# A change to a kernel

A Trainium2 kernel in Tile. Each change is traced through the code before it is run; then its result is given, and at the end why.

## The inputs

From the reference program:

~~~python
kernel_name = 'mk_prb_d2_jaxref_r8_3d2618'
~~~

The reference program's inputs, by name, type and shape:

~~~text
L0_attn_x: float32 [16, 512, 128]
L0_attn_wq_w: float32 [128, 128]
L0_attn_wk_w: float32 [128, 128]
L0_attn_wv_w: float32 [128, 128]
L0_attn_q_norm_w: float32 [128]
L0_attn_k_norm_w: float32 [128]
L0_attn_alpha_w: float32 [1, 8192]
L0_attn_theta_w: float32 [1, 8192]
L0_attn_eta_w: float32 [1, 8192]
L0_attn_mem_w0: float32 [256, 128]
L0_attn_mem_w1: float32 [128, 256]
L0_attn_mem_ln_w: float32 [128]
L0_ffn_conv_w: float32 [128, 128, 3]
L0_ffn_conv_b: float32 [128]
L0_ffn_wqkv: float32 [384, 128]
L0_ffn_bqkv: float32 [384]
L0_ffn_wo: float32 [128, 128]
L0_ffn_bo: float32 [128]
L0_ffn_ln1_g: float32 [128]
L0_ffn_ln1_b: float32 [128]
L0_ffn_gate_w: float32 [128, 8]
L0_ffn_gate_b: float32 [8]
L0_ffn_w1: float32 [8, 128, 512]
L0_ffn_b1: float32 [8, 512]
L0_ffn_w2: float32 [8, 512, 128]
L0_ffn_b2: float32 [8, 128]
L0_ffn_ln2_g: float32 [128]
L0_ffn_ln2_b: float32 [128]
L1_attn_Wqkv_w: float32 [384, 128]
L1_attn_Wqkv_b: float32 [384]
L1_attn_conv_w: float32 [128, 128, 3]
L1_attn_conv_b: float32 [128]
L1_attn_out_w: float32 [128, 128]
L1_attn_out_b: float32 [128]
L1_ffn_gate_weight: float32 [32, 128]
L1_ffn_gate_up_proj: float32 [32, 192, 128]
L1_ffn_down_proj: float32 [32, 128, 96]
~~~

## The kernel

This version passes the check below. Parts that the changes do not touch are left out, as marked.

~~~python
from contextlib import ExitStack
import numpy as np
import concourse.bass as bass
import concourse.tile as tile
from concourse import mybir
from concourse._compat import with_exitstack
F32 = mybir.dt.float32
I32 = mybir.dt.int32
FR = mybir.dt.float32r
BF = mybir.dt.bfloat16
AF = mybir.ActivationFunctionType
ALU = mybir.AluOpType
AX = mybir.AxisListType
P = 128
B, S, D = 16, 512, 128
N = B * S
TB = S // P
CHUNK = 64
NC = S // CHUNK
INTER = 256
HEADS, DH = 16, 8
NG = 4
NT8, NH = 8, 4
EXP0, DFF = 8, 512
EXP1, FF1, TOPK = 32, 96, 8
NTILE = N // P
BASE_LR = 0.01
TURN = 2750
ARRAY = 860
SCALE = 1.0 / float(np.sqrt(DH))
BIG = 3.0e38
XW = D + EXP1
ROWSA = ["qn", "kn", "mln"]
ROWS0 = ["g1", "b1n", "bv0", "bo0"]
ROWSB = ["g2", "b2n", "bv1", "bo1"]
COLS = {"cb0": 0, "bq0": 1, "bk0": 2, "bq1": 3, "bk1": 4, "cb1": 5, "iota": 6, "fb": 7}
NCOLS = 7 + EXP0 * 4
CONST = {"ident": 128, "ones": 128}
CONST0 = {"selp": 128, "mjc": 64, "mc": 8, "w3": 192}
CONST1 = {"tri": 128, "caus": 512, "eoff": 32}
PA = {"wq": 128, "wk": 128, "wv": 128, "mem": 512, "w1T": 256}
PB = {"cw": 384, "wq": 128, "wk": 128, "wv": 128, "wo": 128}
PD = {"wq": 128, "wk": 128, "wv": 128, "cw": 384, "wo": 128, "gw": 32}
def offsets(table):
    out, at = {}, 0
    for name, width in table.items():
        out[name] = (at, at + width)
        at += width
    return out, at
class Pack:
    def __init__(self, t, table):
        self.t, (self.at, _) = t, offsets(table)
    def __call__(self, name):
        lo, hi = self.at[name]
        return self.t[:, lo:hi]
def bc(ap, axis, n):
    u = ap.unsqueeze(axis)
    shape = list(u.shape)
    shape[axis] = n
    return u.to_broadcast(shape)
@with_exitstack
def network(ctx: ExitStack, tc: tile.TileContext, a, out):
    nc = tc.nc
    PSUM = bass.MemoryType.PSUM
    const = ctx.enter_context(tc.tile_pool(name="const", bufs=1))
    dram = ctx.enter_context(tc.tile_pool(name="dram", bufs=1, space=bass.MemoryType.DRAM))
    sm = ctx.enter_context(tc.tile_pool(name="sm", bufs=4))
    acc = dram.tile([N + P, D], F32, name="acc")
    ao = dram.tile([B, P, TB, D], F32, name="ao")
    x1d = dram.tile([2, B, P, S], F32, name="x1d")
    xw = dram.tile([N, XW], F32, name="xw")
    xt = dram.tile([2, B, P, S], F32, name="xt")
    ctab = dram.tile([EXP1 * NTILE, P], F32, name="ctab")
    zrow = dram.tile([2, NH, S], F32, name="zrow")
    rowd = {
        n: [dram.tile([NT8, 2, 32, S], F32, name=f"{n}{i}") for i in range(3)]
        for n in ("rq0", "rk0", "rq1", "rk1", "r2")
    }
    topd = [dram.tile([TB * 16, P], F32, name=f"top{i}") for i in range(4)]
# ... lines 80 to 84 left out
    def load(pool, name, shape):
        t = pool.tile(shape, F32, bufs=1, name="sb_" + name)
        nc.sync.dma_start(t, a[name])
        return t
    def load_rows(pool, name, names):
        t = pool.tile([P, len(names) * D], F32, bufs=1, name="sb_" + name)
        nc.sync.dma_start(t, a[name].partition_broadcast(P))
        return {n: t[:, i * D : (i + 1) * D] for i, n in enumerate(names)}
    C = Pack(load(const, "const", [P, sum(CONST.values())]), CONST)
# ... lines 94 to 97 left out
    gates0 = [const.tile([P, P], F32, name=f"pr{i}") for i in range(2)]
    for t in gates0:
        nc.gpsimd.memset(t, 0.0)
    nhalf = const.tile([P, 8], F32, name="nhalf")
    nc.gpsimd.memset(nhalf, -0.5)
    phalf = const.tile([P, 1], F32, name="phalf")
    nc.gpsimd.memset(phalf, 0.5)
    totT = const.tile([EXP1, NTILE], F32, name="totT")
    row = load_rows(const, "rowsC", ["gb"])
    def col(name, i=0):
        k = COLS[name] + i
        return cols[:, k : k + 1]
    pools, done, locks, clock, newest, cleared, held, read, cell = {}, {}, set(), [0], [None], [None], [0], [0], []
    lent = set()
    def mark(*m):
        done[m] = clock[0]
    def after(*marks, lag=0):
        while not all(m in done and clock[0] >= done[m] + lag for m in marks):
            yield
    def acquire(name):
        while name in locks:
            yield
        locks.add(name)
    def take(free, got):
        while not free:
            yield
        got.append(free.pop(0))
    def room():
        while held[0] >= pools["work"]:
            yield
    def hold(name):
        held[0] += 1
        return work(name)
    def drop():
        read[0] += 1
    def work(name):
        return pools["ps"].tile([P, 512], F32, tag="bank", bufs=5, name=name)
    def toks(ap):
        return ap.rearrange("p (t d) -> p t d", d=P)
    def flat(ap):
        return ap.rearrange("p t d -> p (t d)")
    load_ns, look_ns, array_ns, at_ffn = [0.0], [0.0], [0.0], [-9]
    def mm(o, lhsT, rhs, start=True, stop=True):
        n = int(np.prod(rhs.shape[1:]))
        if lhsT.dtype == FR:
            load_ns[0] += 0.5 * (0.45 * n + 105)
        else:
            t = 0.42 * n if lhsT.shape[-1] == 32 and n >= P else 2 * max(0.834 * n, 110)
            load_ns[0] += t
            array_ns[0] += t
        nc.tensor.matmul(o, lhsT=lhsT, rhs=rhs, start=start, stop=stop)
    def fill():
        n = int((ARRAY - array_ns[0]) / 1.67) // P * P
        if clock[0] - at_ffn[0] > 2 and n > 0 and held[0] < pools["work"]:
            o = work("fill")
            nc.tensor.matmul(o[:, 0:n], lhsT=ident, rhs=cell[0][:, 0:n], start=True, stop=True)
        array_ns[0] = 0.0
    def rsqrt(dst, src, scale, eps, n):
        t = sm.tile([P, n], F32, tag="rs_t", name="rs_t")
        nc.gpsimd.tensor_scalar(t, src, scale, eps, ALU.mult, ALU.add)
        nc.gpsimd.tensor_tensor(dst, t, nhalf[:, :n], ALU.pow)
    def moments(src, out):
        st = sm.tile([P, TB, 6], F32, tag="ln_st", name="ln_st")
        mv = sm.tile([P, TB, 2], F32, tag="ln_mv", name="ln_mv")
        rs = sm.tile([P, TB], F32, tag="ln_rs", name="ln_rs")
        for t in range(TB):
            nc.vector.bn_stats(st[:, t, :], src[:, t, :])
            nc.vector.bn_aggr(mv[:, t, :], st[:, t, :])
            if t == 1:
                yield
        rsqrt(rs, mv[:, :, 1], 1.0, 1e-5, TB)
        out.append((mv, rs))
        yield
    def layernorm(dst, src, gain=None, shift=None, on=None):
# ... lines 172 to 174 left out
        for t in range(TB):
# ... lines 176 to 178 left out
            if t % 2 == 1:
                yield
        if gain is not None:
            nc.gpsimd.tensor_tensor(dst, dst, bc(gain, 1, TB), ALU.mult)
            yield
            nc.gpsimd.tensor_tensor(dst, dst, bc(shift, 1, TB), ALU.add)
            yield
    def turn4(src, name="tp"):
        tp = work(name)
        for t in range(4):
            nc.tensor.transpose(tp[:, t * P : (t + 1) * P], src(t), ident)
        load_ns[0] += 600
        array_ns[0] += 600
        return tp
    def transpose_tokens(dst, src):
        nc.scalar.copy(dst, turn4(lambda t: src[:, t, :]))
    def rms_rows(dst, y, n, pool):
        ss = sm.tile([P, n], F32, tag="ss", name="ss")
        for t in range(n):
            sq = pool.tile([P, D], F32, tag="junk", name="sq")
            nc.scalar.activation(sq, y[:, t, :], AF.Square, accum_out=ss[:, t : t + 1])
        rsqrt(dst, ss, 1.0 / D, 1e-6, n)
    def ends(stage, name):
        yield from stage
        mark(*name)
    def idle(n):
        for _ in range(n):
            yield
    class Turns:
        def __init__(self, stages):
            self.stages, self.live, self.turn = stages, [], 0
        def run(self, until=None):
            while (self.stages or self.live) and (until is None or not until()):
                self.live += [x[1:] for x in self.stages if x[0] <= self.turn]
                self.stages = [x for x in self.stages if x[0] > self.turn]
                self.live.sort(key=lambda x: x[0])
                newest[0] = cleared[0] = None
                step = lambda x: next(x[1], StopIteration) is not StopIteration
                left = [x for x in self.live if x[0] == 0 and step(x)]
                with ExitStack() as behind:
                    if newest[0] is not None:
                        behind.enter_context(tc.issue_after(newest[0].ins))
                    left += [x for x in self.live if x[0] == 1 and step(x)]
                    if cleared[0] is not None:
                        behind.enter_context(tc.issue_after(cleared[0].ins))
                    left += [x for x in self.live if x[0] > 1 and step(x)]
                self.live = left
                self.turn += 1
                fill()
                held[0] -= read[0]
                read[0] = 0
                load_ns[0] = look_ns[0] = 0.0
                locks.discard("values")
                clock[0] = self.turn
    def padded_values(pool, i):
        vp = pool.tile([P, TB, HEADS, 32], F32, bufs=1, name=f"vp{i}")
        return ready_values(vp)
    def ready_values(vp):
        nc.gpsimd.memset(vp, 0.0)
        for j in range(2):
            nc.gpsimd.memset(
                vp.rearrange("p t (b j) x -> p (t b) j x", j=2)[:, :, j, 16 * j + DH : 16 * j + DH + 1], 1.0
            )
        free_values.append(vp)
        yield
    def split_rows(p, bias, order, dst):
        yield from acquire("split")
        hi = att.tile([P, S], FR, tag="hi", bufs=1, name="hi")
        lo = att.tile([P, S], FR, tag="lo", bufs=1, name="lo")
# ... lines 248 to 251 left out
        at = dst.rearrange("t r (d j) s -> j (t r d) s", j=4)
# ... lines 253 to 256 left out
    def project_values(w, bias, src, vp):
# ... lines 258 to 265 left out
        for j in range(2):
            nc.vector.tensor_tensor(
                v[:, :, :, j, 16 * j : 16 * j + DH], src[:, :, :, j, :], bc(b8[:, :, j, :], 1, TB), ALU.add
            )
        drop()
        yield
    def widths(causal):
        for i in range(TB):
            n = S if not causal else S - i * P
            per = {S: 1, 3 * P: 1, 2 * P: 2, P: 4}[n]
            for t in range(0, NH, per):
                yield i, n, per, t
    def rows_in(slot, c, src_q, src_k):
        q, kx, _ = slot
        for r in range(2):
            for dst, src in ((q, src_q), (kx, src_k)):
                nc.sync.dma_start(
                    dst[64 * r : 64 * r + 32, :, :].bitcast(F32),
                    src[NH * c : NH * c + NH, r].rearrange("t x s -> x t s"),
                )
            nc.sync.dma_start(q[64 * r + 32 : 64 * r + 34, :, :].bitcast(F32), zrow)
    def largest(slot, causal):
        q, k, at = slot
        yield from acquire("p1")
        nm = att.tile([P, TB, 2, NH], F32, tag="nm", bufs=2, name="nm")
        for i, n, per, t in widths(causal):
            qt = TB - 1 - i
            look_ns[0] = {S: 2050, 3 * P: 1800, 2 * P: 2450, P: 3000}[n] if causal else 1750
            sv = [work("s1")[:, 0 : per * n].rearrange("p (i n) -> p i n", i=per) for r in range(2)]
            for u in range(per):
                for r in range(2):
                    rr = slice(64 * r, 64 * r + 64)
                    mm(sv[r][:, u, :], q[rr, t + u, qt * P : (qt + 1) * P], k[rr, t + u, :n])
            for r in range(2):
                if causal and per == 1:
                    newest[0] = nc.vector.tensor_tensor_reduce(
                        out=sv[r][:, 0, :], in0=sv[r][:, 0, :], in1=row["caus"][:, S - n :], scale=1.0, scalar=-BIG,
# ... lines 303 to 305 left out
                if causal:
                    dg = sv[r][:, :, n - P : n]
                    nc.vector.tensor_tensor(dg, dg, bc(row["caus"][:, S - P :], 1, per), ALU.add)
                newest[0] = nc.vector.tensor_reduce(nm[:, qt, r, t : t + per], sv[r], AX.X, ALU.max)
            yield
        locks.remove("p1")
        padded = maxima.pop(0)
        maxima.append(padded)
        mp = padded[:, 0 : TB * 16].rearrange("p (t r i x) -> p t r i x", t=TB, r=2, i=2)
        nc.vector.tensor_scalar(mp[:, :, :, 0, :].bitcast(FR), nm, -1.0, None, ALU.mult)
# ... lines 316 to 319 left out
        yield from room()
        tp = work("tpm")
        nc.tensor.transpose(tp[:, 0:P], padded, ident)
        m = att.tile([TB * 16, P], FR, tag="m", bufs=1, name="m")
        nc.scalar.copy(m, tp[0 : TB * 16, 0:P])
        nc.sync.dma_start(at, m.bitcast(F32))
        at = at.rearrange("(a r i t) s -> r i t a s", r=2, i=2, t=NH)
        for r in range(2):
            rows = q[64 * r + 32 : 64 * r + 34, :, :].bitcast(F32)
            nc.sync.dma_start(rows.rearrange("i t (a s) -> i t a s", s=P), at[r])
        yield
    def weighted(slot, vp, c, causal, cn, name):
        q, k, _ = slot
        yield from acquire("p2")
        cnv = cn.rearrange("p t (a c j d) -> p (t a) c j d", c=2, j=2, d=DH)
        old, last = [], []
        got = []
        def values(heads):
            for head in heads:
                kt, n, t, r, e = head
                lent.discard(id(head))
                g = 2 * (t % 2) + r
                j = t // 2
                mm(
                    got[0][32 * g : 32 * g + 32, S - n :], vp[:, kt, 4 * g + 2 * c + j, :], e,
                    start=(kt == 0 and j == 0), stop=(kt == TB - 1 and j == 1),
                )
            if kt == TB - 1 and t == NH - 1:
                cs = att.tile([P, S], F32, tag="cs", bufs=1, name="cs")
                nc.scalar.copy(cs, got[0])
                locks.remove("ctx")
                last.append(cs)
        def tail(least):
            if not got and "ctx" not in locks:
                locks.add("ctx")
                got.append(pools["ps"].tile([P, 512], F32, tag="ctx", bufs=1, name="pc"))
            if got and len(old) >= least:
                locks.add("values")
                for _ in range(min(len(old) // 4, 2)):
                    values([old.pop(0) for _ in range(4)])
        for i, (kt, n, per, t) in enumerate(widths(causal)):
            while len(old) >= pools["heads"] and not got and "ctx" in locks:
                yield
            s = pools["ps"].tile([P, 2, 512], F32, tag="p2", bufs=pools["p2"], name="s2")
            sv = s[:, :, 0 : per * n].rearrange("p r (i n) -> p r i n", i=per)
            for u in range(per):
                for r in range(2):
                    rr = slice(64 * r, 64 * r + 64)
                    mm(sv[:, r, u, :], k[rr, t + u, kt * P : (kt + 1) * P], q[rr, t + u, S - n :])
            tail(pools["heads"])
            pool = pools["weights"][i % len(pools["weights"])]
            e = pool.tile([P, 2, 512], F32, tag="e", bufs=3, name="e")
            nc.scalar.activation(e[:, :, 0 : per * n], s[:, :, 0 : per * n], AF.Exp, scale=SCALE)
            ev = e[:, :, 0 : per * n].rearrange("p r (i n) -> p r i n", i=per)
            if causal:
                for r in range(2):
                    cleared[0] = nc.gpsimd.affine_select(
                        out=ev[:, r, :, 0:P], in_=ev[:, r, :, 0:P], pattern=[[0, per], [1, P]],
                        compare_op=ALU.is_ge, fill=0.0, base=0, channel_multiplier=-1,
                    )
            for u in range(per):
                for r in range(2):
                    old.append((kt, n, t + u, r, ev[:, r, u, :]))
                    if pool is pools["mid"]:
                        lent.add(id(old[-1]))
            yield
        locks.remove("p2")
        free_slots.append(slot)
        turns.stages.append((turns.turn, 2, ends(summed(old, tail, last, c, cnv), name)))
    def summed(old, tail, last, c, cnv):
        while old:
            tail(4)
            yield
        cs, = last
        yield from room()
        held[0] += 1
        tp = turn4(lambda t: cs[:, t * P : (t + 1) * P], "tpc")
        yield
        tv = tp.rearrange("p (b j x) -> p b j x", j=2, x=16)
        rec = sm.tile([P, TB * NG, 2], F32, tag="rec", name="rec")
        nc.vector.reciprocal(rec, tv[:, :, :, DH])
        nc.vector.tensor_tensor(cnv[:, :, c], tv[:, :, :, 0:DH], bc(rec, 3, DH), ALU.mult)
        drop()
        yield
    def conv(o, w, src):
        mm(o, w(1), src, stop=False)
        mm(o[:, 1:S], w(0), src[:, 0 : S - 1], start=False, stop=False)
        mm(o[:, 0 : S - 1], w(2), src[:, 1:S], start=False)
    credit, fetched = [0.0], {}
    def fetch1(w1, w2, e):
        w1[e] = ff.tile([P, DFF], F32, tag="ew1", bufs=2, name="ew1")
        nc.sync.dma_start(w1[e], a["ew1"][:, e, :])
    def fetch2(w1, w2, e):
        w2[e] = ff.tile([P, 4, D], F32, tag="ew2", bufs=2, name="ew2")
        nc.sync.dma_start(w2[e], a["ew2"][:, e])
    def fetch0(b):
        x1T = ff.tile([P, S], F32, tag="x1T", bufs=1, name="x1T")
        nc.sync.dma_start(x1T, x1d[1, b])
        fetched[b] = x1T, {}, {}
        fetch1(*fetched[b][1:], 0)
        fetch2(*fetched[b][1:], 0)
    def ffn(b):
        yield from after(("x1", b))
        ac = ff.tile([P, TB, D], F32, tag="x1", bufs=1, name="ac")
# ... lines 424 to 430 left out
        prT = ff.tile([P, P], F32, tag="y", bufs=2, name="prT")
        def gate():
# ... lines 433 to 437 left out
            mx = sm.tile([P, TB], F32, tag="mx", name="mx")
            nc.vector.tensor_tensor(pr, pgt, bc(row["gb"][:, 0:EXP0], 1, TB), ALU.add)
            drop()
            nc.vector.tensor_reduce(mx, pr, AX.X, ALU.max)
            nc.vector.tensor_tensor(pr, pr, bc(mx, 2, EXP0), ALU.subtract)
            yield
            nc.scalar.activation(pr, pr, AF.Exp)
            yield
            sp = sm.tile([P, TB], F32, tag="sp", name="sp")
            nc.vector.tensor_reduce(sp, pr, AX.X, ALU.add)
            nc.vector.reciprocal(sp, sp)
            nc.vector.tensor_tensor(pr, pr, bc(sp, 2, EXP0), ALU.mult)
            yield
            yield from room()
            ptp = work("ptp")
            nc.tensor.transpose(ptp[:, 0:P], padded, ident)
            nc.scalar.copy(prT, ptp[:, 0:P])
            yield from idle(2)
            yield from room()
            pb2 = work("pb2")
            mm(pb2, prT, eb2)
            y = ff.tile([P, TB, D], F32, tag="y", bufs=2, name="y")
# ... lines 460 to 463 left out
        def first(i):
            e, f = divmod(i, 4)
            if e + 1 < EXP0 and f < 2:
                (fetch1, fetch2)[f](w1, w2, e + 1)
            ph = work("phe")
            mm(ph, w1[e][:, f * P : (f + 1) * P], x1T)
            hs[i] = ff.tile([P, S], F32, tag="hTe", bufs=3, name="hTe")
            nc.scalar.activation(hs[i], ph, AF.Relu, bias=col("fb", i))
            if i == n - 1 and ("x1", b + 1) in done:
                fetch0(b + 1)
        def second(i):
# ... lines 475 to 478 left out
            for t in range(TB):
                nc.tensor.matmul(
                    pye[0][:, t, :], lhsT=h[:, t * P : (t + 1) * P], rhs=w2[e][:, f, :],
                    start=(f == 0 and t == 0), stop=(f == 3), skip_group_check=True,
                )
            if f == 3:
                y = ff.tile([P, TB, D], F32, tag="y", bufs=2, name="y")
# ... lines 486 to 490 left out
        for i in range(1, n):
            units += [(first, i), (second, i - 1)]
        units.append((second, n - 1))
        gating, at = gate(), 0
        while at < len(units):
            at_ffn[0] = clock[0]
            credit[0] = min(credit[0] + TURN - load_ns[0], 4000)
            more = int(max(credit[0] + 500, 0) // 1000)
            if pools["pairs"]:
                more = more // 2 * 2 if "values" not in locks or more > 3 else 0
            if credit[0] > -2000:
                more = max(more, int((look_ns[0] - load_ns[0] - 400) / 1000 + 0.7))
            for fn, u in units[at : at + more]:
                if held[0] >= pools["work"] - (fn is second and u % 4 == 0):
                    break
                fn(u)
                at += 1
                credit[0] -= 1000
            next(gating, None)
            yield
        yield
        nc.sync.dma_start(x1d[0, b], flat(ac))
        mark("ffn", b)
        yield
    ORDERED = {mybir.EngineType.PE}
    NT = B // 2
    main = ExitStack()
    att = main.enter_context(tc.tile_pool(name="att", bufs=1))
    early = main.enter_context(ExitStack())
    fa = early.enter_context(tc.tile_pool(name="fa", bufs=2, side="right"))
    ff = main.enter_context(tc.tile_pool(name="ff", bufs=1))
    ps = main.enter_context(tc.tile_pool(name="psum", bufs=1, space=PSUM))
    pools.update(ps=ps, p2=1, work=3, weights=[att], mid=None, heads=4, pairs=True)
    Wt = Pack(load(fa, "pb", [P, sum(PB.values())]), PB)
    cell.append(Wt.t)
    row.update(load_rows(fa, "rows0", ROWS0))
    free_slots, free_values = [], []
    def score_slot(pool, i, on):
        q = pool.tile([P, NH, S], FR, bufs=1, name=f"qx{i}")
        k = pool.tile([P, NH, S], FR, bufs=1, name=f"kx{i}")
        return ready_slot((q, k, topd[i]), on)
    def ready_slot(slot, on):
        for t, value in zip(slot, (0.0, 1.0)):
            on.memset(t.bitcast(F32), value)
            yield
        free_slots.append(slot)
    fresh = [score_slot(att, i, (nc.gpsimd, nc.vector, nc.gpsimd)[i]) for i in range(3)]
    fresh += [padded_values(att, i) for i in range(2)]
    maxima = [att.tile([P, P], F32, bufs=1, name=f"mp{i}") for i in range(2)]
    for t in maxima:
        nc.gpsimd.memset(t, 0.0)
    th = const.tile([P, NT, NC], F32, name="th")
    gates = const.tile([P, 2, NC], F32, name="gates")
    beta = const.tile([P, NC], F32, name="beta")
    eta = gates[:, 1, :]
    main.enter_context(tc.manual_schedule(engines=ORDERED))
    def logistic(ap):
        nc.vector.tensor_scalar(ap, ap, 0.5, 0.5, ALU.mult, ALU.add)
    def norm0(p0):
        zero = p0.tile([P, D], F32, bufs=1, name="zero")
        nc.gpsimd.memset(zero, 0.0)
        nc.sync.dma_start(acc[N : N + P, :], zero)
        nc.sync.dma_start(zrow.rearrange("i t (a s) -> (i t a) s", s=P), zero[0 : 8 * NH, :])
        C0 = Pack(load(p0, "const0", [P, sum(CONST0.values())]), CONST0)
        xnT = p0.tile([P, N], F32, bufs=1, name="xnT")
        live["xnT"] = xnT
        def one(b):
            xb = p0.tile([P, TB, D], F32, tag="xb", bufs=8, name="xb")
            with ExitStack() as first:
                if b < 4:
                    first.enter_context(tc.high_priority())
                nc.sync.dma_start(xb, x_b[b])
            yield from layernorm(xb, xb, on=(nc.vector,) if b < 4 else (nc.vector, nc.gpsimd))
            yield from room()
            transpose_tokens(xnT[:, b * S : (b + 1) * S], xb)
            nc.sync.dma_start(xt[0, b], xnT[:, b * S : (b + 1) * S])
            mark("xn", b)
            yield
        yield from side(*[one(b) for b in range(B)])
        x_bct = xnT.rearrange("p (bc t) -> p bc t", t=CHUNK)
        w3 = C0("w3").rearrange("p (t g) -> p t g", g=3)
        yield from room()
# ... lines 573 to 577 left out
        gT = p0.tile([3, P], F32, bufs=1, name="gT")
# ... lines 579 to 581 left out
        yield from room()
        pgt = work("pg3")[:, 0:3]
        nc.tensor.transpose(pgt, gT, ident[0:3, 0:3])
        g3 = p0.tile([P, 3], F32, bufs=1, name="g3")
        nc.vector.tensor_copy(g3, pgt)
        gr = p0.tile([P, 80], F32, bufs=1, name="gr")
# ... lines 588 to 591 left out
        yield from room()
        pg2 = work("pg2")
        mm(pg2[:, 0:64], C0("selp"), gr[:, 0:64])
        mm(pg2[:, 64:80], ones, gr[:, 64:80])
# ... lines 596 to 604 left out
    def silu_half(dst, lhs, w):
        yield from room()
        p = hold("pj")
        for t in range(4):
            mm(p[:, t * D : (t + 1) * D], lhs(t), w)
        nc.scalar.activation(dst, p, AF.Tanh)
        yield
        nc.vector.scalar_tensor_tensor(dst, dst, 1.0, p, ALU.add, ALU.mult)
        drop()
        yield
    def side(*parts):
        going, parts = [], list(parts)
        while parts or going:
            if parts:
                going.append(parts.pop(0))
            going = [g for g in going if next(g, StopIteration) is not StopIteration]
            yield
    def timed(*parts):
        parts, at = list(parts), 0
        while parts:
            parts = [(t, g) for t, g in parts if t > at or next(g, StopIteration) is not StopIteration]
            at += 1
            yield
    def scan(s1):
        A = Pack(load(s1, "pa", [P, sum(PA.values())]), PA)
        row.update(load_rows(s1, "rowsA", ROWSA))
        for n in ("wq", "wk", "wv"):
            nc.scalar.mul(A(n), A(n), 0.5)
# ... lines 633 to 636 left out
        surp = s1.tile([P, 2 * INTER], F32, name="surp")
        nc.gpsimd.memset(surp, 0.0)
        sln = s1.tile([P, D], F32, name="sln")
        nc.gpsimd.memset(sln, 0.0)
        def tokens_of(c):
            xc = s1.tile([P, B, CHUNK], F32, tag="gy", name="xc")
            nc.sync.dma_start(xc, xt[0].rearrange("b p (c t) -> c p b t", t=CHUNK)[c])
            return xc.rearrange("p b t -> p (b t)")
        ks = {}
        def project(c):
            xc = tokens_of(c)
            yield from idle(3)
            k = s1.tile([P, NT, D], F32, tag="k", bufs=2, name="k")
            v = s1.tile([P, NT, D], F32, tag="v", bufs=2, name="v")
            def half(dst, w, q):
                return silu_half(
                    flat(dst[:, 4 * q : 4 * q + 4, :]),
                    lambda t: xc[:, (4 * q + t) * P : (4 * q + t + 1) * P], A(w),
                )
# ... lines 656 to 658 left out
            rk = sm.tile([P, NT], F32, tag="r_k", name="r_k")
            rms_rows(rk, k, NT, s1)
            yield
            nc.gpsimd.tensor_tensor(k, k, bc(row["kn"], 1, NT), ALU.mult)
            yield
            nc.gpsimd.tensor_tensor(k, k, bc(rk, 2, D), ALU.mult)
            yield
            nc.gpsimd.tensor_tensor(v, k, v, ALU.subtract)
            yield from idle(2)
            mark("keys", c)
        def step(c):
            yield from after(("keys", c))
            k, kv = ks.pop(c)
            eb = s1.tile([P, 2 * INTER + D], F32, tag="eb", name="eb")
            def before():
                yield from idle(4)
                for s_, m_, lo, hi in ((surp, mem, 0, 2 * INTER), (sln, ln, 2 * INTER, 2 * INTER + D)):
                    nc.gpsimd.tensor_scalar(s_, s_, eta[:, c : c + 1], None, ALU.mult)
                    yield
                    nc.gpsimd.tensor_scalar(eb[:, lo:hi], m_, beta[:, c : c + 1], None, ALU.mult)
                    yield
                    nc.gpsimd.tensor_tensor(eb[:, lo:hi], eb[:, lo:hi], s_, ALU.add)
                    yield
            kT = s1.tile([P, NT * P], F32, tag="kT", name="kT")
            h = s1.tile([P, NT, INTER], F32, tag="h", name="h")
            ds = s1.tile([P, NT, INTER], F32, tag="ds", name="ds")
            hT = [s1.tile([P, 2, S], F32, tag=f"hT{q}", name=f"hT{q}") for q in range(2)]
            ry = sm.tile([P, NT], F32, tag="r_y", name="r_y")
            tr = sm.tile([P, NT], F32, tag="tr", name="tr")
            m = sm.tile([P, NT], F32, tag="m", name="m")
            yh = s1.tile([P, NT, D], F32, tag="yh", name="yh")
            g, late = [None, None], {}
            def turned(dst, src, q):
                yield from room()
                nc.scalar.copy(dst[:, q * S : (q + 1) * S], turn4(src))
                yield
            def hidden(q):
# ... lines 696 to 700 left out
                sg = s1.tile([P, 2, INTER], F32, tag="sg", bufs=2, name="sg")
# ... lines 702 to 710 left out
            def hidden_turned(q, i):
                yield from room()
                tp = turn4(lambda t: h[:, 4 * q + t, i * P : (i + 1) * P])
                nc.scalar.copy(hT[q][:, i, :], tp)
                yield
            def gradient(q):
                a4 = slice(4 * q, 4 * q + 4)
                yield from room()
                py = toks(work("py"))
                for t in range(4):
                    for i in range(2):
# ... lines 722 to 727 left out
                gt = s1.tile([P, 2, 4, D], F32, tag=f"hT{q}", name="gt")
                gq, tq = gt[:, 0], gt[:, 1]
                g[q] = gq
                yield from idle(3)
                nc.vector.tensor_tensor(yq, yq, bc(ry[:, a4], 2, D), ALU.mult)
                nc.gpsimd.tensor_tensor(tr[:, a4], ry[:, a4], th[:, a4, c], ALU.mult)
                yield
                nc.vector.tensor_tensor(gq, yq, bc(ln, 1, 4), ALU.mult)
                yield
                nc.vector.tensor_tensor(gq, gq, kv[:, a4, :], ALU.add)
                yield from after(("read", c + 1) if c + 1 < NC else ("read", c))
                if q == 0:
                    late["gy"] = s1.tile([P, NT, D], F32, tag="gy", name="gy")
# ... lines 741 to 743 left out
                yield
                nc.vector.tensor_tensor(tq, gy, bc(ln, 1, 4), ALU.mult)
                yield
                nc.gpsimd.tensor_tensor(gy, gy, bc(th[:, a4, c], 2, D), ALU.mult)
# ... lines 748 to 759 left out
            def back(q):
                yield from room()
                pp = hold("pdh").rearrange("p (t i) -> p t i", i=INTER)
                for t in range(2):
                    mm(pp[:, t, :], dyT[:, (2 * q + t) * P : (2 * q + t + 1) * P], w1)
                dq = ds[:, 2 * q : 2 * q + 2, :]
                yield
                nc.vector.tensor_tensor(dq, dq, pp, ALU.mult)
                drop()
                yield
# ... lines 770 to 775 left out
            dyT = s1.tile([P, NT * P], F32, tag="kT", name="dyT")
# ... lines 777 to 792 left out
            if c + 2 < NC:
                turns.stages.append((turns.turn, 3, project(c + 2)))
            n2 = sm.tile([P, 2], F32, tag="n2", name="n2")
            junk = s1.tile([P, 2 * INTER], F32, tag="sg", bufs=2, name="junk")
            nc.scalar.activation(junk, pgr, AF.Square, accum_out=n2[:, 0:1])
            nc.scalar.activation(junk[:, 0:D], pln, AF.Square, accum_out=n2[:, 1:2])
            gsb = s1.tile([P, 2 * INTER + D], F32, tag="kT", name="gsb")
# ... lines 800 to 803 left out
            n1 = sm.tile([P, 1], F32, tag="n1", name="n1")
            nc.vector.scalar_tensor_tensor(n1, n2[:, 1:2], 1.0 / P, n2[:, 0:1], ALU.mult, ALU.add)
            yield
            yield from room()
            pn = work("pn")[:, 0:1]
            mm(pn, ones, n1)
            cl = sm.tile([P, 1], F32, tag="cl", name="cl")
# ... lines 811 to 815 left out
            nc.vector.tensor_scalar(cl, cl, 1.0, -1.0, ALU.min, ALU.mult)
            whole, tail = slice(0, 2 * INTER), slice(2 * INTER, 2 * INTER + D)
            nc.vector.scalar_tensor_tensor(mem, gsb[:, whole], cl, eb[:, whole], ALU.mult, ALU.add)
            nc.vector.scalar_tensor_tensor(ln, gsb[:, tail], cl, eb[:, tail], ALU.mult, ALU.add)
            yield
            yield from room()
            nc.vector.scalar_tensor_tensor(surp, gsb[:, whole], cl, surp, ALU.mult, ALU.add)
            nc.vector.scalar_tensor_tensor(sln, gsb[:, tail], cl, sln, ALU.mult, ALU.add)
            pw = work("pw")[:, 0:INTER]
            for i in range(2):
                nc.tensor.transpose(pw[:, i * P : (i + 1) * P], w1[:, i * P : (i + 1) * P], ident)
            nc.scalar.copy(w1T.rearrange("p i o -> p (i o)"), pw)
            yield
        turns.stages.append((turns.turn, 3, project(0)))
        turns.stages.append((turns.turn + 12, 3, project(1)))
        for c in range(NC):
            yield from step(c)
        def readout(b):
            xb = s1.tile([P, TB, D], F32, tag=("k", "v")[b % 2], bufs=2, name="xb")
            nc.sync.dma_start(xb, x_b[b])
            xT = s1.tile([P, S], F32, tag=("hT0", "kT")[b % 2], name="xTr")
            nc.sync.dma_start(xT, xt[0, b])
            yield from idle(2)
            q = s1.tile([P, TB, D], F32, tag=("yh", "eb", "gy")[b % 3], name="rq")
            yield from silu_half(flat(q), lambda t: xT[:, t * P : (t + 1) * P], A("wq"))
            rq = sm.tile([P, TB], F32, tag="r_q", name="r_q")
            rms_rows(rq, q, TB, s1)
            nc.gpsimd.tensor_tensor(q, q, bc(row["qn"], 1, TB), ALU.mult)
            nc.gpsimd.tensor_tensor(q, q, bc(rq, 2, D), ALU.mult)
            yield from idle(5)
            yield from room()
            qT = s1.tile([P, S], F32, tag="sg", bufs=2, name="qT")
            transpose_tokens(qT, q)
            yield from idle(1)
            hT = s1.tile([P, 2, S], F32, tag=("h", "ds")[b % 2], name="hTq")
            def hidden(i):
                yield from room()
                pp = hold("ppq")
                mm(pp, w0T[:, i * P : (i + 1) * P], qT)
                nc.scalar.activation(hT[:, i, :], pp, AF.Tanh, scale=0.5)
                nc.scalar.activation(hT[:, i, :], hT[:, i, :], AF.Copy, scale=0.5, bias=0.5)
                yield
                nc.vector.tensor_tensor(hT[:, i, :], hT[:, i, :], pp, ALU.mult)
                drop()
                yield
            yield from side(hidden(0), hidden(1))
            yield from room()
            py = toks(work("pyq"))
            for t in range(TB):
                for i in range(2):
                    mm(py[:, t, :], hT[:, i, t * P : (t + 1) * P], w1T[:, i, :], start=(i == 0), stop=(i == 1))
            ry = sm.tile([P, TB], F32, tag="r_yq", name="r_yq")
            y = s1.tile([P, TB, D], F32, tag=("h", "ds")[b % 2], name="yq")
            nc.scalar.copy(y, py)
            rms_rows(ry, y, TB, s1)
            yield from idle(3)
            nc.vector.tensor_tensor(y, y, bc(ry, 2, D), ALU.mult)
            nc.gpsimd.tensor_tensor(y, y, bc(ln, 1, TB), ALU.mult)
            nc.gpsimd.tensor_tensor(y, y, q, ALU.add)
            nc.gpsimd.tensor_tensor(y, y, xb, ALU.add)
# ... lines 876 to 878 left out
        live, b = [], 0
        while live or b < B:
            if b < B:
                live.append(readout(b))
                b += 1
            for _ in range(6):
                live = [g for g in live if next(g, StopIteration) is not StopIteration]
                yield
    live = {}
    def front0(b):
# ... lines 889 to 892 left out
        else:
            xT = fa.tile([P, S], F32, tag="st", bufs=2, name="xT")
            nc.sync.dma_start(xT, xt[0, b])
            yield from idle(2)
        yield from room()
        pcv = work("pcv")
        conv(pcv, lambda j: Wt("cw")[:, j * P : (j + 1) * P], xT)
        xcT = z["xcT"] = fa.tile([P, S], F32, tag="xcT", bufs=3, name="xcT")
# ... lines 901 to 914 left out
    def tops(layer, b, i, c):
        yield from after(("rows", layer, b, i))
        got, z = [], live[layer, b]
        yield from take(free_slots, got)
        z[i, c] = got[0]
        rows_in(got[0], c, z["r2"] if i else z["rq"], z["rk"])
        yield from idle(3)
        yield from largest(got[0], layer == 1)
        mark("tops", layer, b, i, c)
    def back(layer, b, i, c):
        yield from after(("tops", layer, b, i, c), lag=5)
        yield from after(("vals", layer, b))
        z = live[layer, b]
        if c == 0:
            z["cn"] = (l1 if layer else fa).tile([P, TB, D], F32, tag="cn", bufs=2, name="cn")
        yield from weighted(z[i, c], z["vp"], c, layer == 1, z["cn"], ("back", layer, b, i, c))
    def post0(b):
        yield from after(("back", 0, b, 0, 0), ("back", 0, b, 0, 1))
        z = live.pop((0, b))
        xcT, cn = z["xcT"], z["cn"]
        free_values.append(z["vp"])
        yield from room()
        cT = fa.tile([P, S], F32, tag="st", bufs=2, name="cT")
# ... lines 938 to 945 left out
        x1 = fa.tile([P, TB, D], F32, tag="x1", bufs=1, name="x1")
        yield
        nc.vector.tensor_tensor(x1, po, bc(row["bo0"], 1, TB), ALU.add)
        drop()
        yield
# ... lines 951 to 954 left out
        x1T = fa.tile([P, S], F32, tag="st", bufs=2, name="x1T")
# ... lines 956 to 959 left out
    def experts0():
        for b in range(B):
            yield from ffn(b)
    TA = 32
    posts = [post0(b) for b in range(B)]
    turns = Turns(
        [(60, 6, experts0())]
        + [(b * TA, 4, front0(b)) for b in range(B)]
# ... lines 968 to 971 left out
    with tc.tile_pool(name="p0", bufs=1) as p0:
        turns.stages += [(t, 2, stage) for t, stage in zip((0, 8, 22, 2, 24), fresh)]
        stage = norm0(p0)
        turns.stages.append((0, 3, ends(stage, ("norm0",))))
        turns.run(until=lambda: ("norm0",) in done)
    with tc.tile_pool(name="scan", bufs=1) as s1:
        turns.stages.append((turns.turn, 3, ends(scan(s1), ("scan",))))
        turns.run(until=lambda: ("scan",) in done)
    l1 = main.enter_context(tc.tile_pool(name="l1", bufs=2))
    mw = main.enter_context(tc.tile_pool(name="mow", bufs=1))
    D1 = Pack(load(l1, "pd", [P, sum(PD.values())]), PD)
    C1 = Pack(load(l1, "const1", [P, sum(CONST1.values())]), CONST1)
    row.update(load_rows(l1, "rowsB", ROWSB), caus=C1("caus"), tri=C1("tri"))
    for _ in score_slot(l1, 3, nc.gpsimd):
        pass
    for _ in padded_values(l1, 2):
        pass
    pools["pairs"] = True
    def middle(mid, b):
        yield from after(("ffn", b))
        ac = mid.tile([P, TB, D], F32, tag="am", bufs=2, name="am")
        nc.sync.dma_start(flat(ac), x1d[0, b])
        xa = mid.tile([P, TB, D], F32, tag="st", bufs=4, name="xa")
        nc.sync.dma_start(xa, acc_b[b])
        x2 = mid.tile([P, TB, D], F32, tag="st", bufs=4, name="x2")
        yield from idle(2)
        yield from layernorm(x2, ac, row["g2"], row["b2n"])
        nc.gpsimd.tensor_tensor(x2, x2, xa, ALU.add)
        yield from idle(3)
        nc.sync.dma_start(acc_b[b], x2)
        xwt = mid.tile([P, TB, XW], F32, tag="xwt", bufs=1, name="xwt")
        xn2 = xwt[:, :, 0:D]
        yield from layernorm(xn2, x2)
        yield from idle(3)
        yield from room()
        xT = mid.tile([P, S], F32, tag="st", bufs=4, name="xT2")
        transpose_tokens(xT, xn2)
        nc.sync.dma_start(xt[1, b], xT)
        mark("x2", b)
        yield from idle(2)
        yield from room()
        prl = work("prl")[:, 0 : TB * EXP1].rearrange("p (t e) -> p t e", e=EXP1)
        for t in range(TB):
            mm(prl[:, t, :], xT[:, t * P : (t + 1) * P], D1("gw"))
        lg = sm.tile([P, TB, EXP1], F32, tag="lg", name="lg")
        nc.scalar.copy(lg, prl)
        yield
        t8 = sm.tile([P, TB, TOPK], F32, tag="t8", name="t8")
        lr = sm.tile([P, TB, EXP1], F32, tag="lr", name="lr")
        for t in range(TB):
            nc.vector.max(t8[:, t, :], lg[:, t, :])
            nc.vector.match_replace(lr[:, t, :], t8[:, t, :], lg[:, t, :], -BIG)
            if t == 1:
                yield
        yield
        nc.vector.tensor_tensor(lr, lr, lg, ALU.not_equal)
        nc.vector.tensor_tensor(lg, lg, bc(t8[:, :, 0], 2, EXP1), ALU.subtract)
        yield
        nc.scalar.activation(lg, lg, AF.Exp)
        yield from room()
        pct = work("pct")[:, 0:P]
        mm(pct, lr.rearrange("p t e -> p (t e)"), row["tri"])
        ct = mid.tile([P, P], F32, tag="st", bufs=4, name="ct")
        nc.scalar.copy(ct, pct)
        for t in range(TB):
            of = ct[EXP1 * t : EXP1 * (t + 1), :]
            nc.sync.dma_start(ctab_v[:, b * TB + t, :], of)
            nc.sync.dma_start(totT[:, b * TB + t : b * TB + t + 1], of[:, P - 1 : P])
        yield
        nc.vector.tensor_tensor(lg, lg, lr, ALU.mult)
        sw = sm.tile([P, TB], F32, tag="sw", name="sw")
        nc.vector.tensor_reduce(sw, lg, AX.X, ALU.add)
        nc.vector.reciprocal(sw, sw)
        nc.vector.tensor_tensor(xwt[:, :, D:], lg, bc(sw, 2, EXP1), ALU.mult)
        nc.sync.dma_start(xw_b[b], xwt)
        mark("xw", b)
        yield
    def front1(b):
        yield from after(("x2", b))
        got = []
        yield from take(free_values, got)
        z = live[1, b] = {"vp": got[0]}
        xT = l1.tile([P, S], F32, tag="st", bufs=2, name="xT")
        nc.sync.dma_start(xT, xt[1, b])
        yield from idle(3)
        for n, order in (("q", (0, 0, 1, 1)), ("k", (0, 1, 0, 1))):
            yield from room()
            pj = hold("pj" + n)
            mm(pj, D1("w" + n), xT)
            z["r" + n] = rowd[f"r{n}1"][b % 3]
            yield from split_rows(pj, col(f"b{n}1"), order, z["r" + n])
        mark("rows", 1, b, 0)
        yield from project_values(D1("wv"), row["bv1"], xT, z["vp"])
        mark("vals", 1, b)
    def between(b):
        yield from after(("back", 1, b, 0, 0), ("back", 1, b, 0, 1))
        z = live[1, b]
        yield from room()
        cT = l1.tile([P, S], F32, tag="st", bufs=2, name="cT")
        transpose_tokens(cT, z["cn"])
        yield from idle(2)
# ... lines 1073 to 1078 left out
    def last(b):
        yield from after(("back", 1, b, 1, 0), ("back", 1, b, 1, 1))
        z = live.pop((1, b))
        free_values.append(z["vp"])
        yield from room()
        cT = l1.tile([P, S], F32, tag="st", bufs=2, name="cT")
# ... lines 1085 to 1091 left out
        xo = l1.tile([P, TB, D], F32, tag="st", bufs=2, name="xo")
        nc.vector.tensor_tensor(xo, po, bc(row["bo1"], 1, TB), ALU.add)
        drop()
        if ("counted",) in done:
            nc.sync.dma_start(ao[b], xo)
        else:
            x2 = l1.tile([P, TB, D], F32, tag="st", bufs=2, name="xs")
# ... lines 1099 to 1107 left out
    istar = mw.tile([P, EXP1], F32, name="istar")
    base = mw.tile([P, EXP1], F32, name="base")
    rowi = mw.tile([P, EXP1], I32, name="rowi")
    tok = mw.tile([P, EXP1], F32, name="tok")
    def moe(mo):
# ... lines 1113 to 1115 left out
        while s_ < NTILE:
            nxt = mo.tile([EXP1, NTILE], F32, tag=f"cum{s_}", bufs=1, name=f"cum{s_}")
            nc.vector.tensor_copy(nxt[:, 0:s_], cur[:, 0:s_])
            nc.vector.tensor_tensor(nxt[:, s_:], cur[:, s_:], cur[:, : NTILE - s_], ALU.add)
            cur, s_ = nxt, 2 * s_
        per = 512 // NTILE
        def places(u):
            es = slice(u * per, (u + 1) * per)
            bd = ff.tile([EXP1, per, NTILE], F32, tag="ew1", bufs=2, name="bd")
            nc.vector.tensor_tensor(bd, bc(cur, 1, per), bc(memE[:, es], 2, NTILE), ALU.mult)
            yield
            yield from room()
# ... lines 1128 to 1130 left out
            le = ff.tile([P, per, NTILE], F32, tag="ew2", bufs=2, name="le")
# ... lines 1132 to 1137 left out
            nc.vector.tensor_reduce(base[:, es], le, AX.X, ALU.max)
        yield from side(*[places(u) for u in range(EXP1 // per)])
        nc.vector.tensor_scalar(base, base, -1.0, col("iota"), ALU.mult, ALU.add)
        rowf = mo.tile([P, EXP1], F32, tag="rowf", bufs=1, name="rowf")
# ... lines 1142 to 1144 left out
        def count(e):
            lt = mo.tile([P, P], F32, tag="lt", name="lt")
            nc.vector.tensor_scalar(
                lt, gts[e], base[:, e : e + 1], None, ALU.is_le, ALU.add, accum_out=tok[:, e : e + 1]
            )
        for e in range(EXP1):
            gt = mo.tile([P, P], F32, tag="gt", bufs=12, name="gt")
            nc.gpsimd.indirect_dma_start(
                out=gt, out_offset=None, in_=ctab,
                in_offset=bass.IndirectOffsetOnAxis(ap=rowi[:, e : e + 1], axis=0),
                bounds_check=EXP1 * NTILE - 1, oob_is_err=True,
            )
            gts.append(gt)
            if e >= 8:
                count(e - 8)
# ... lines 1160 to 1167 left out
        gidf = mo.tile([P, EXP1], F32, tag="gidf", bufs=1, name="gidf")
        nc.vector.tensor_scalar(gidf, tok, float(N - 1), None, ALU.min)
        gidx = mo.tile([P, EXP1], I32, tag="gidx", bufs=1, name="gidx")
        nc.vector.tensor_copy(gidx, gidf)
        inv = mo.tile([P, EXP1], F32, tag="inv", bufs=1, name="inv")
        nc.vector.tensor_scalar(inv, tok, float(N), col("iota"), ALU.is_ge, ALU.mult)
        nc.vector.scalar_tensor_tensor(inv, tok, float(N), inv, ALU.min, ALU.add)
        sidx = mo.tile([P, EXP1], I32, tag="sidx", bufs=1, name="sidx")
        nc.vector.tensor_copy(sidx, inv)
        yield
        def fetch(e2):
            es = slice(2 * e2, 2 * e2 + 2)
            gu = mo.tile([P, 2, 2 * FF1], F32, tag="gu", bufs=3, name="gu")
            nc.sync.dma_start(gu, a["gu"][:, es, :])
            dn = mo.tile([FF1, 2, D], F32, tag="dn", bufs=3, name="dn")
            nc.sync.dma_start(dn, a["dn"][:, es, :])
            xg = mo.tile([P, 2, XW], F32, tag="xg", bufs=3, name="xg")
            ahead.append((gu, dn, xg))
            for i in range(2):
                e = 2 * e2 + i
                nc.gpsimd.indirect_dma_start(
                    out=xg[:, i, :], out_offset=None, in_=xw,
                    in_offset=bass.IndirectOffsetOnAxis(ap=gidx[:, e : e + 1], axis=0),
                    bounds_check=N - 1, oob_is_err=True,
                )
                yield
        def pair(e2, gu, dn, xg):
            yield from room()
            tp = work("tpx")[:, 0 : 2 * P]
            for i in range(2):
                nc.tensor.transpose(tp[:, i * P : (i + 1) * P], xg[:, i, 0:D], ident)
            xgT = mo.tile([P, 2, P], F32, tag="xgT", name="xgT")
            nc.scalar.copy(xgT.rearrange("p i c -> p (i c)"), tp)
            yield
            yield from room()
            pgu = work("pgu")[0:FF1, :].rearrange("p (u i c) -> p u i c", u=2, i=2)
            for u in range(2):
                for i in range(2):
                    mm(pgu[:, u, i, :], gu[:, i, u * FF1 : (u + 1) * FF1], xgT[:, i, :])
            pgs = ff.tile([FF1, 2, 2, P], F32, tag="y", bufs=2, name="pgs")
            he = mo.tile([FF1, 2, P], F32, tag="he", name="he")
# ... lines 1209 to 1218 left out
            eo = mo.tile([P, 2, D], F32, tag="eo", name="eo")
# ... lines 1220 to 1227 left out
            for i in range(2):
# ... lines 1229 to 1231 left out
                nc.gpsimd.indirect_dma_start(
                    out=acc, out_offset=bass.IndirectOffsetOnAxis(ap=sidx[:, e : e + 1], axis=0),
                    in_=eo[:, i, :], in_offset=None,
                    bounds_check=N + P - 1, oob_is_err=True, compute_op=ALU.add,
                )
            yield
        ahead, going = [], [side(fetch(0), fetch(1))]
        yield from idle(2)
        at = e2 = 0
        while going or e2 < EXP1 // 2:
            if at % 3 == 2 and e2 < EXP1 // 2:
                going.append(pair(e2, *ahead.pop(0)))
                if e2 + 2 < EXP1 // 2:
                    going.append(fetch(e2 + 2))
                e2 += 1
            going = [g for g in going if next(g, StopIteration) is not StopIteration]
            at += 1
            yield
        mark("moe")
    def total(b):
# ... lines 1252 to 1255 left out
        x1 = ff.tile([P, TB, D], F32, tag="hTe", bufs=3, name="fin")
        nc.sync.dma_start(x1, acc_b[b])
        x2 = ff.tile([P, TB, D], F32, tag="hTe", bufs=3, name="fin2")
# ... lines 1259 to 1264 left out
    def begun(b, i, c):
        early = 0 if b < B - 1 else 12 if i else 16 + 8 * c
        return t0 + b * TBB + 20 + 66 * i + 11 * c - early
    turns.stages += (
        [(t0 + b * TBB + 14, 4, front1(b)) for b in range(B)]
        + [(begun(b, i, c), 0, tops(1, b, i, c)) for b in range(B) for i in range(2) for c in range(2)]
# ... lines 1271 to 1274 left out
    with tc.tile_pool(name="mid", bufs=1) as mid:
        turns.stages += [(t0 + b * TBB, 4, middle(mid, b)) for b in range(B)]
        pools.update(weights=[att, mid], mid=mid, heads=8)
        turns.run(until=lambda: ("x1", B - 1) in done)
        turns.run(until=lambda: not any(x[1] in posts for x in turns.live))
        cell[0] = D1.t
        early.close()
        fb = main.enter_context(tc.tile_pool(name="fb", bufs=1, side="right"))
        turns.run(until=lambda: ("xw", B - 1) in done)
        pools.update(weights=[att, fb])
        turns.run(until=lambda: not lent)
    with tc.tile_pool(name="mo", bufs=2) as mo:
# ... lines 1287 to 1291 left out
def head_of(t, r):
    return 4 * (2 * (t % 2) + r) + 2 * (t // 4) + (t % 4) // 2
ORDER = [DH * head_of(t, r) + d for t in range(NT8) for r in range(2) for d in range(DH)]
# ... lines 1295 to 1371 left out
def kernel(**inputs):
# ... lines 1373 to 1376 left out
    for name, v in layouts(inputs).items():
        arrays[f"in_{name}"] = v
        args[name] = nc.dram_tensor(
            f"in_{name}", v.shape, mybir.dt.from_np(v.dtype), kind="ExternalInput"
        ).ap()
    out = nc.dram_tensor("out_0", (B, S, D), F32, kind="ExternalOutput").ap()
# ... lines 1383 to 1387 left out
~~~

## The check

Each version is built for the chip and then run in the instruction-level simulator with its race detector on. The run must end, and the outputs must be finite and agree with the reference within bounds. A version can fail by a data race, a semaphore race, a deadlock, NaN or inf, wrong values, a read of memory that it has not written, or a refusal by the build. The simulator fills memory that was never written with NaN and refuses most reads of bytes that still belong to an earlier tile. Tile gives a tile its slot at its first write; tiles of one tag take their slots in the order in which the code first writes them, while other ready work may be reordered; a deadlock over slots is found when the kernel is built.

## Change 1, to the kernel above

~~~diff
--- before.py
+++ after.py
@@ -368,7 +368,7 @@
                     mm(sv[:, r, u, :], k[rr, t + u, kt * P : (kt + 1) * P], q[rr, t + u, S - n :])
             tail(pools["heads"])
             pool = pools["weights"][i % len(pools["weights"])]
-            e = pool.tile([P, 2, 512], F32, tag="e", bufs=3, name="e")
+            e = pool.tile([P, 2, 512], F32, tag="e", bufs=1 if pool is fa else 3, name="e")
             nc.scalar.activation(e[:, :, 0 : per * n], s[:, :, 0 : per * n], AF.Exp, scale=SCALE)
             ev = e[:, :, 0 : per * n].rearrange("p r (i n) -> p r i n", i=per)
             if causal:
@@ -520,7 +520,7 @@
     fa = early.enter_context(tc.tile_pool(name="fa", bufs=2, side="right"))
     ff = main.enter_context(tc.tile_pool(name="ff", bufs=1))
     ps = main.enter_context(tc.tile_pool(name="psum", bufs=1, space=PSUM))
-    pools.update(ps=ps, p2=1, work=3, weights=[att], mid=None, heads=4, pairs=True)
+    pools.update(ps=ps, p2=1, work=3, weights=[att, att, att, fa], mid=None, heads=8, pairs=True)
     Wt = Pack(load(fa, "pb", [P, sum(PB.values())]), PB)
     cell.append(Wt.t)
     row.update(load_rows(fa, "rows0", ROWS0))
@@ -1013,11 +1013,11 @@
         prl = work("prl")[:, 0 : TB * EXP1].rearrange("p (t e) -> p t e", e=EXP1)
         for t in range(TB):
             mm(prl[:, t, :], xT[:, t * P : (t + 1) * P], D1("gw"))
-        lg = sm.tile([P, TB, EXP1], F32, tag="lg", name="lg")
+        lg = xwt[:, :, D:]
         nc.scalar.copy(lg, prl)
         yield
         t8 = sm.tile([P, TB, TOPK], F32, tag="t8", name="t8")
-        lr = sm.tile([P, TB, EXP1], F32, tag="lr", name="lr")
+        lr = mid.tile([P, TB, EXP1], F32, tag="lr", bufs=1, name="lr")
         for t in range(TB):
             nc.vector.max(t8[:, t, :], lg[:, t, :])
             nc.vector.match_replace(lr[:, t, :], t8[:, t, :], lg[:, t, :], -BIG)
@@ -1042,7 +1042,7 @@
         sw = sm.tile([P, TB], F32, tag="sw", name="sw")
         nc.vector.tensor_reduce(sw, lg, AX.X, ALU.add)
         nc.vector.reciprocal(sw, sw)
-        nc.vector.tensor_tensor(xwt[:, :, D:], lg, bc(sw, 2, EXP1), ALU.mult)
+        nc.vector.tensor_tensor(lg, lg, bc(sw, 2, EXP1), ALU.mult)
         nc.sync.dma_start(xw_b[b], xwt)
         mark("xw", b)
         yield
~~~

### Trace

1. The diff, in order.
 - Hunk 1: in `weighted`, `e` gets `bufs=1` when its pool is `fa`, else 3 (tag "e", 2·512·4 = 4096 bytes per partition).
 - Hunk 2: the layer-0 settings become `weights=[att, att, att, fa]` and `heads=8`; `p2=1` stays.
 - Hunk 3: `lg` becomes `xwt[:, :, D:]`, and `lr` moves from `sm` (4 buffers) to `mid` (1 buffer).
 - Hunk 4: the last multiply writes `lg` in place.

2. Space. `fa` gains 4096 bytes. `sm` loses two tags of 4·(4·32·4) = 2048 bytes each, so 4096. `mid` gains 512. The full total cannot be formed from the printed lines, but growth is at most 512 bytes.

3. Hunks 3 and 4: who writes the last 32 columns of `xwt` before they are read? `nc.scalar.copy(lg, prl)` does, before `nc.vector.max`. `layernorm(xn2, x2)` receives only columns 0:D. Exp, subtract and both multiplies run in place over equal access patterns, and `xw_b[b]` is stored afterwards. `lr` stays contiguous, so `lr.rearrange("p t e -> p (t e)")` is still a [128,128] operand. All operands are SBUF, or a PSUM read by ScalarE, which the Trainium skill's PSUM page permits. Nothing breaks here.

4. Does the single `lr` buffer form a cycle? `lr` of batch b+1 is first written after `xwt` of b+1. That `xwt`, also a single buffer, already waits for the store of b, which follows the last read of `lr` of b. The new wait adds nothing.

5. Hunk 1 names: `fa` exists before any `weighted` runs. By `early.close()`, `weights` is `[att, mid]` and `turns.run` has waited for `x1` of the last batch. No write into a closed `fa` appears.

6. One layer-0 `weighted` call, A. `widths(False)` gives 16 trips with per=1, each adding two heads that share one `e`. Trips 0 to 3 take att, att, att, fa, and `old` holds 8. Trip 4 issues its score matmul, then `tail(8)` pops min(8//4, 2) = 2 batches, all 8 heads. Those reads are issued before the new `e`, so its slot can free. Trips 8 and 12 repeat this. Inside one call the ring works.

7. The end of A. Trips 12 to 15 leave 8 heads in `old`, holding all three `att` slots and the one `fa` slot. Their value matmuls are issued only by `summed`, through `tail(4)`. `summed` is appended to `turns.stages` when A resumes after trip 15, in turn T, and becomes live in turn T+1 at priority 2.

8. Call B, waiting on `acquire("p2")`. `locks.remove("p2")` happens in turn T. If B stands after A in the live list, it runs trip 0 in turn T: score matmul into tag "p2", then an Exp into an `e` from `att`. That `e` needs the slot of A's trip 12, 13 or 14, none of whose readers is issued yet.

9. Turn T+1. Which comes first, B trip 1 or A's `summed`? `cleared[0]` is set only inside `weighted` in the printed lines, and `Turns.run` tests it between the priority-1 group and the `x[0] > 1` group. This points to `back` at priority 1; its stage list is left out. B trip 1 is then issued before the values of A. `manual_schedule(engines=ORDERED)` with PE keeps TensorE in code order.

10. The cycle. B trip 1's score matmul needs the sole "p2" buffer, freed by B trip 0's Exp. That Exp needs an `att` slot. The slot needs A's value matmuls, which stand behind B trip 1's score matmul on PE. Each waits on the next.

11. Does the old setting close the same way? With `heads=4`, pops fall on even trips, so A ends with 4 heads in 2 of 3 slots. B trip 0 takes the third. B trip 1's score matmul passes, its Exp waits, and `summed` in that turn frees the slots. One spare slot carried it. The new version has 4 slots and 4 held, so no spare. The later `[att, mid]` setting with `heads=8` has 6 slots and 2 spare.

12. Does B really start in turn T? A start in T+1 would be safe, since `summed` would issue all 8 heads before B trip 1. Layer-0 start turns are left out. `TA = 32` equals two calls of 16 trips, and `largest` also takes 16 trips under lock "p1", so the marks for c=0 and c=1 tend to fall 16 turns apart, making B ready as A ends. Over 16 batches, a same-turn handover is very likely.

13. Weighing. Space and the `middle` edits hold as far as printed. The handover leaves no free `e` slot while PE order places a dependent score matmul before the releasing ones. The forecast is a deadlock over slots found at build, resting on the inferred priority and the same-turn handover.

Verdict before the run: it deadlocks (chance of passing: 20 in 100).

### Result

The version deadlocked.

~~~text
DeadlockException: Deadlock detected!
Tile ew1_2733 (needed by I-2734, InstDMACopy from kernel.py::411) is waiting for a slot of tag 'ew1' (without tag= or offset=, a tile's tag is its name) of pool 'ff' (bufs=2); all of that tag's slots are held by ew1_2190, ew1_2398.
Tile ew2_2842 (needed by I-2843, InstDMACopy from kernel.py::414) is waiting for a slot of tag 'ew2' (without tag= or offset=, a tile's tag is its name) of pool 'ff' (bufs=2); all of that tag's slots are held by ew2_2192, ew2_2404.
Tile e_1327 (needed by I-1328, InstActivation from kernel.py::372) is waiting for a slot of tag 'e' (without tag= or offset=, a tile's tag is its name) of pool 'att' (bufs=3); all of that tag's slots are held by e_1222, e_1241, e_1275.
Tile s2_1357 (needed by I-1358, InstMatmult from kernel.py::148) is waiting for a slot of tag 'p2' of pool 'psum' (bufs=1); all of that tag's slots are held by s2_1324.
If the tiles on a line above must be live at the same time, raise bufs= for their tag or give some of them another tag.
  line 1383, in kernel: with tile.TileContext(nc) as tc:
~~~

## Trying a fix

Step 10 found this cycle. `s2_1357` is the score matmul waiting for the sole "p2" buffer held by `s2_1324`; `e_1327` is the Exp that must release it; `e_1222`, `e_1241` and `e_1275` are the held `att` slots. The `ew1` and `ew2` waits follow from the stalled TensorE.

~~~diff
--- before.py
+++ after.py
@@ -521,5 +521,5 @@
     ff = main.enter_context(tc.tile_pool(name="ff", bufs=1))
     ps = main.enter_context(tc.tile_pool(name="psum", bufs=1, space=PSUM))
-    pools.update(ps=ps, p2=1, work=3, weights=[att, att, att, fa], mid=None, heads=8, pairs=True)
+    pools.update(ps=ps, p2=1, work=3, weights=[att, att, att, fa], mid=None, heads=6, pairs=True)
     Wt = Pack(load(fa, "pb", [P, sum(PB.values())]), PB)
     cell.append(Wt.t)
~~~

With `heads=6`, one batch of four pops on each odd trip from trip 3. The queue then alternates between 4 and 6, and a call ends holding only trips 14 and 15: one `att` slot and the `fa` slot. The next call's trips 0 and 1 find two free `att` slots before `summed` runs. Space is unchanged from the failing version. Remaining risks are a total that does not fit, the switch to `[att, mid]` during a call, and left-out stage priorities. Chance of passing: 82 in 100.

The patched version passed the check.

The run confirms that `heads=6` removes the deadlock for the check; the patched version was not run on a chip. It cures the fault without undoing the change: the `fa` slot stays, and the queue limit is still above the old 4. It gives up `heads=8` in layer 0 and the two-batch pops. That `ew1` and `ew2` wait on the stalled TensorE is likely, not shown. No run tested hunk 1, 3 or 4 alone.

## Why change 1 failed

The deciding rule comes from the code and the message: where TensorE keeps code order, a slot whose readers are issued behind an instruction cannot serve the work that this instruction waits for. Where, as here, the next call's trip 1 score matmul is issued before the value matmuls of `summed`, the heads left at a call's end must therefore leave a slot of `e` free for the next call's trip 0. Before the change `heads=4` protected these lines: a call ended with two of three `att` slots held and one spare, enough until `summed` ran.

On a chip. The build stops while the instructions are being ordered, so no program exists and nothing reaches a chip.

The trace in hindsight. Steps 7 to 10 decided it: 8 held heads, four slots, and a dependent score matmul ahead of the releasing ones. Step 11's "6 slots and 2 spare" holds for the 16-trip layer-0 calls; a causal layer-1 call has 11 trips and ends with 8 heads in one `e`, leaving 5 spare.

Step 9 inferred the priority of `back` from `cleared`, and step 12 guessed the same-turn handover from `TA = 32`; both stage lists are left out. The message fits both: it shows the next score tile waiting while the old `e` slots are held, but it names neither a priority nor a turn. The space and `lr` doubts of steps 2 to 4 are settled for the check by the patched version, which passed with those hunks unchanged.

To carry over. When a change raises how many items a pipelined stage holds back, count the slots still held at its end against the pool, then find whether their readers are issued before or after the first instruction on the ordered engine that waits, directly or through other work, for one of those slots.
